# A change to a kernel

A Trainium2 kernel in raw Bass. Each change is traced through the code before it is run; then its result is given, and at the end why.

## The inputs

From the reference program:

~~~python
kernel_name = 'mk_decoder_postln_d1_seqx_r8_e7f242'
~~~

The reference program's inputs, by name, type and shape:

~~~text
x: float32 [32, 128, 128]
ctx_1024: float32 [32, 77, 128]
L0_attn_Wq: float32 [128, 128]
L0_attn_bq: float32 [128]
L0_attn_Wk: float32 [128, 128]
L0_attn_bk: float32 [128]
L0_attn_Wv: float32 [128, 128]
L0_attn_bv: float32 [128]
L0_attn_Wo: float32 [128, 128]
L0_attn_bo: float32 [128]
L0_xattn_W_Q: float32 [16, 128, 64]
L0_xattn_W_K: float32 [16, 128, 64]
L0_xattn_W_V: float32 [16, 128, 64]
L0_xattn_W_O: float32 [1024, 128]
L0_ffn_Wr: float32 [128, 8]
L0_ffn_W1: float32 [8, 128, 512]
L0_ffn_b1: float32 [8, 512]
L0_ffn_W2: float32 [8, 512, 128]
L0_ffn_b2: float32 [8, 128]
~~~

## The kernel

This version passes the check below. Parts that the changes do not touch are left out, as marked.

~~~python
from contextlib import ExitStack
import concourse.bass as bass
from concourse import mybir
ALU = mybir.AluOpType
ACT = mybir.ActivationFunctionType
AX = mybir.AxisListType
F32 = mybir.dt.float32
F32R = mybir.dt.float32r
BF16 = mybir.dt.bfloat16
I32 = mybir.dt.int32
P = 128
B = 32
PAIRS = B // 2
KEYS = 77
HEADS = 16
DK = 64
HK = HEADS * KEYS
CH = -(-HK // P)
HKP = CH * P
E = 8
F = 512
FC = F // P
EPS = 1e-5
SELF_SCALE = 1.0 / 8.0
CROSS_SCALE = 1.0 / 8.0
ROW = P + E
RING_BANKS = 4
VOT_UNITS = [(("VOT", h), "ahead") for h in range(HEADS)]
A_UNITS = [(("A", h), "prep") for h in range(HEADS)]
P2T_UNITS = [[(("P2T", e, g), "cross") for g in range(3)] for e in range(2)]
UNITS = [
# ... lines 32 to 42 left out
SLOT = [{name: k for k, (name, _) in enumerate(units)} for units in UNITS]
LEAD = {"ahead": 2, "prep": 1, "cross": 0, "post": -1}
BY_DVE = (8, 9, 10, 11)
GROUPS = [(0, 4), (4, 8), (8, CH)]
TOKENS = B * P
TOPK = max(4, -(-2 * TOKENS // E))
SB = TOPK // P
NONE = float(TOKENS)
WARM = {"start": 12, "end": 7, "context": 5, ("fold", 0, 0): 3, ("turn", 0, 1): 10, ("turn", 1, 1): 3}
ROUNDS = 15
FOUR = 0x40800000
NBIT = 21
def answer_shift(r):
    return 2 * (ROUNDS - 1 - r) - NBIT
LEFTS = sum(answer_shift(r) > 0 for r in range(ROUNDS))
def shifted_four(r):
    k = answer_shift(r)
    v = FOUR << k & 0xFFFFFFFF if k >= 0 else FOUR >> -k
    return v - (1 << 32) if v >> 31 else v
def clip(n, most):
    return max(0, min(n, most)) if isinstance(n, int) else n
def bank_of(at, name):
    return SLOT[at[1]][name] % RING_BANKS
def step_before(at):
    p, parity, nth = at
    return p - 1, 1 - parity, nth - parity
def active(step, stage):
    return stage is not None and 0 <= step + LEAD[stage] < PAIRS
def fills_before(at, name):
    p, parity, nth = at
    bank = bank_of(at, name)
    steady = not isinstance(p, int)
    first = 2 - parity if steady else p
    total = sum(active(q, stage) for q in range(-2, first) for k, (_, stage) in enumerate(UNITS[q % 2])
                if k % RING_BANKS == bank)
    total += sum(active(first, stage) for k, (_, stage) in enumerate(UNITS[parity][:SLOT[parity][name]])
                 if k % RING_BANKS == bank)
    if steady:
        each = sum(stage is not None and k % RING_BANKS == bank for units in UNITS for k, (_, stage) in enumerate(units))
        total = each * (nth - 1) + total
    return total
def by_act(c):
    return 2 if c == B // 4 - 1 else 4 - (c % 2 == 0)
def wait(eng, sem, count):
    if isinstance(count, int) and count <= 0:
        return
    eng.wait_ge(sem, count)
def wait_apart(eng, sem, count, passed):
    wait(eng, sem, count)
    if not isinstance(count, int):
        eng.sem_inc(passed, 1)
def attention_steps(eng, step):
    def at(p, parity, nth):
        steady = not isinstance(p, int)
        step(p, parity, nth, steady or p + 2 < PAIRS, steady or -1 <= p < PAIRS - 1, steady or 0 <= p < PAIRS,
             steady or p > 0)
    at(-2, 0, -1)
    at(-1, 1, 0)
    at(0, 0, 0)
    with eng.Fori(0, (PAIRS - 4) // 2) as i:
        at(2 * i + 1, 1, i + 1)
        at(2 * i + 2, 0, i + 1)
    for p in range(PAIRS - 3, PAIRS + 1):
        at(p, p % 2, (p + 1) // 2)
def decoder_layer(nc, x, ctx_1024, Wq, bq, Wk, bk, Wv, bv, Wo, bo, W_Q, W_K, W_V, W_O, Wr, W1, b1, W2, b2, out):
    ctx = ExitStack()
    with ctx:
        def sb(name, shape, dt=F32):
            return ctx.enter_context(nc.sbuf_tensor(name, shape, dt))
        def sem(name):
            return ctx.enter_context(nc.semaphore(name))
        PS = ctx.enter_context(nc.psum_tensor("PS", [P, 8, 512], F32))
# ... lines 115 to 124 left out
        xg = shared1[:, :].rearrange("p (b s n) -> p b s n", b=3, s=SB)
# ... lines 126 to 129 left out
        with ExitStack() as attention:
            def part(name, shape, dt=F32):
                return attention.enter_context(nc.sbuf_tensor(name, shape, dt))
# ... lines 133 to 135 left out
        MT = [t[:, 0:HEADS, :] for t in halves]
        NN = [t[:, HEADS:2 * HEADS, :] for t in halves]
        fin = sb("fin", [P, B, P])
        w1 = sb("w1", [P, E, F])
# ... lines 140 to 143 left out
        b2b = sb("b2b", [P, E, P])
# ... lines 145 to 165 left out
        A = shared3[:, :].rearrange("p (b n) -> p b n", b=4)
        hid = shared3[:, 0:FC * TOPK].rearrange("p (c t) -> p c t", c=FC)
        VOT = sb("VOT", [P, 4, HKP])
        VO = [t.rearrange("p (e c d) -> p e c d", e=2, c=CH)
              for t in (VOeven[:, :], shared1[:, 0:2 * HKP])]
        pc = sb("pc", [P, 2, HK])
        onehot = pc[:, :, :].rearrange("p e n -> p (e n)")[:, 0:B * P // 2].bitcast(BF16).rearrange(
            "p (b s) -> p b s", b=B)
        pn = sb("pn", [P, 2, HKP])
        ye = pn[:, :, :].rearrange("p e n -> p (e n)")[:, 0:2 * TOPK].rearrange("p (b s d) -> p b s d", b=2, s=SB)
        pT = sb("pT", [P, 2, HKP])
        xeT = pT[:, 0, 0:TOPK]
# ... lines 178 to 206 left out
        before = sb("before", [P, P], BF16)
# ... lines 208 to 217 left out
        iota = sb("iota", [P, P], I32)
        iotab = sb("iotab", [P, B], I32)
        iotap = sb("iotap", [P, 1], I32)
        pcol = sb("pcol", [P, 1])
        hot8 = sb("hot8", [P, B, SB], BF16)
        tokens = sb("tokens", [P, B, SB, 2], BF16)
        idx = sb("idx", [P, E, SB], I32)
        votflat = VOT[:, :, :].rearrange("p b n -> p (b n)")
        yb = votflat[:, 0:SB * P].rearrange("p (s d) -> p s d", s=SB)
        landed = votflat[:, SB * P:SB * P + TOKENS].rearrange("p (b d) -> p b d", b=B)
        zeros = sb("zeros", [P, 4 * P])
        stf = sb("stf", [P, B, 6])
        mvf = sb("mvf", [P, B, 2])
        vef = sb("vef", [P, B])
        rsf = sb("rsf", [P, B])
        nmf = sb("nmf", [P, B])
        self_in = sem("self_in")
# ... lines 235 to 240 left out
        consts = sem("consts")
# ... lines 242 to 290 left out
        onehot_done = sem("onehot_done")
# ... lines 292 to 298 left out
        hid_done = sem("hid_done")
        ye_full = sem("ye_full")
        ye_added = sem("ye_added")
        ye_done = sem("ye_done")
        cleared = sem("cleared")
        scattered = [sem(f"scattered{k}") for k in range(2)]
        fin_x = sem("fin_x")
        landed_in = [sem(f"landed_in{c}") for c in range(B // 4)]
        landed_added = sem("landed_added")
        fin_var = sem("fin_var")
        fin_rstd = sem("fin_rstd")
        fin_shifted = sem("fin_shifted")
        fin_done = sem("fin_done")
        fin_pool = sem("fin_pool")
        fin_dve = sem("fin_dve")
        out_done = sem("out_done")
        table = nc.dram_tensor("table", [TOKENS, ROW], F32, kind="Internal").ap()
        spread = [nc.dram_tensor(f"spread{e}", [TOKENS, P], F32, kind="Internal").ap() for e in range(E)]
        x_pairs = x.rearrange("(q e) t d -> q t e d", e=2)
        c_pairs = ctx_1024.rearrange("(q e) s d -> q s e d", e=2)
        def ring_wait_free(eng, at, name):
            wait(eng, free[bank_of(at, name)], fills_before(at, name))
        def ring_wait_full(eng, at, name):
            wait(eng, full[bank_of(at, name)], fills_before(at, name) + 1)
        def ring_wait_copied(eng, at, name):
            wait(eng, free[bank_of(at, name)], fills_before(at, name) + 1)
        HID_BANKS = (5, 6, 0)
        CONSTS = 20 + 2 * (P // E) - 1 + 3
        SETUP = ([("self", 0, 0), ("fold", 0, 0)] + [("turn", w, g) for w in range(2) for g in range(2)]
                 + [("M", 0, g) for g in range(4)] + [("turn", 2, g) for g in range(2)] + [("N", 2, g) for g in range(4)])
        def setup_wait_copied(eng, k):
            if k in DVE_UNITS:
                eng.wait_ge(setup_dve, DVE_UNITS.index(k) + 1)
            else:
                eng.wait_ge(setup_act, ACT_UNITS.index(k) + 1)
        def setup_copy(k, copy):
            kind, w, g = SETUP[k]
# ... lines 336 to 346 left out
        PRODUCTS = [k for k, (kind, _, _) in enumerate(SETUP) if kind in "MN"]
        ACT_UNITS = [k for k in range(len(SETUP)) if k in PRODUCTS or k % 2]
        DVE_UNITS = [k for k in range(len(SETUP)) if k in PRODUCTS or not k % 2]
        block = ctx.enter_context(nc.Block())
        @block.sync
        def _(sp):
            for k, w in enumerate((Wq, Wk, Wv, Wo)):
                sp.dma_start(wself[:, k, :], w).then_inc(self_in, 16)
            for k, w in enumerate((W_Q, W_K)):
                sp.dma_start(wheads[:, k, :].rearrange("m (h k) -> m h k", h=HEADS),
# ... lines 357 to 359 left out
            for k in range(2):
                sp.dma_start(cin[k][:, :, :], c_pairs[k]).then_inc(c_in[k], 16)
            sp.dma_start(won[:, :, :], W_O.rearrange("(c p) o -> p c o", p=P)).then_inc(wo_in, 16)
            sp.dma_start(xin[0][:, :, :], x_pairs[0]).then_inc(x_in[0], 16)
            def load(at, q):
                if not (isinstance(q, int) and q < 2):
                    wait_apart(sp, full[bank_of(step_before(at), "xT")], fills_before(step_before(at), "xT") + 1, passed_sp)
                    wait_apart(sp, xbo_done, at[0] + 2, passed_sp)
                parity = at[1]
                sp.dma_start(xin[1 - parity][:, :, :], x_pairs[q]).then_inc(x_in[1 - parity], 16)
            def load_context(at, q):
                at = step_before(at)
                wait_apart(sp, full[bank_of(at, "cT")], fills_before(at, "cT") + 1, passed_sp)
                for k in range(2):
                    sp.dma_start(cin[k][:, :, :], c_pairs[q + k]).then_inc(c_in[k], 16)
            def store(q, parity):
                wait_apart(sp, x2_done, 2 * q + 2, passed_sp)
                tab = table.rearrange("(q e t) d -> q t e d", e=2, t=P)
                sp.dma_start(tab[q, :, :, 0:P], x2[parity][:, :, :]).then_inc(stored[parity], 16)
            def step(p, parity, nth, ahead, prep, cross, post):
                if not isinstance(p, int) or p + 3 < PAIRS:
                    load((p, parity, nth), p + 3)
                if parity == 1 and (not isinstance(p, int) or p + 3 < PAIRS):
                    load_context((p, parity, nth), p + 3)
                if post:
                    store(p - 1, 1 - parity)
            attention_steps(sp, step)
            sp.dma_start(w1[:, :, :], W1.rearrange("e d f -> d e f")).then_inc(w1_in, 16)
            sp.dma_start(w2[:, :, :, :].rearrange("p e c d -> p (e c) d"),
                         W2.rearrange("e (c p) d -> p (e c) d", p=P)).then_inc(w2_in, 16)
            for k in range(2):
                sp.wait_ge(stored[k], 16 * PAIRS // 2)
            sp.wait_ge(gates_done, 1)
            by_token = table.rearrange("(b t) d -> t b d", t=P)
            sp.dma_start(by_token[:, :, P:ROW], gates[:, :, :]).then_inc(gates_stored, 16)
            sp.dma_start(fin[:, :, :], by_token[:, :, 0:P]).then_inc(fin_x, 16)
            for e in range(E):
                sp.wait_ge(scattered[e % 2], 16 * SB * (e // 2 + 1))
                rows = spread[e].rearrange("(b t) d -> t b d", t=P)
                for c in range(B // 4):
                    if e:
                        sp.wait_ge(landed_added, B // 4 * (e - 1) + c + 1)
                    sp.dma_start(landed[:, 4 * c:4 * c + 4, :], rows[:, 4 * c:4 * c + 4, :]).then_inc(landed_in[c], 16)
            for c in range(B // 4):
                sp.wait_ge(fin_done, sum(by_act(k) for k in range(c + 1)))
                sp.wait_ge(fin_pool, c // 2 + 1)
                if c == B // 4 - 1:
                    sp.wait_ge(fin_dve, 1)
                sp.dma_start(out.rearrange("b t d -> t b d")[:, 4 * c:4 * c + 4, :],
                             fin[:, 4 * c:4 * c + 4, :]).then_inc(out_done, 16)
            sp.wait_ge(gates_stored, 16)
            sp.wait_ge(out_done, 16 * (B // 4))
        def blocks_through(e, n):
            return 2 * e + 1 + (n if e == E - 1 else n // 4)
        def y_bank(e, h, s):
            if e == E - 1:
                return PS[:, (1, 2, 3, 4)[s], h * P:(h + 1) * P]
            return PS[:, 1 + h, s * P:(s + 1) * P]
        @block.gpsimd
        def _(pool):
# ... lines 420 to 426 left out
            pool.memset(pn[:, :, HK:HKP], 0.0).then_inc(consts, 1)
            pool.iota(iota[:, :], [[1, P]], base=0, channel_multiplier=0).then_inc(consts, 1)
            pool.iota(iotab[:, :], [[P, B]], base=0, channel_multiplier=0).then_inc(consts, 1)
            pool.iota(iotap[:, :], [[1, 1]], base=0, channel_multiplier=1).then_inc(consts, 1)
            pool.memset(three[:, 3:4], 0).then_inc(consts, 1)
            pool.iota(three[:, 0:3], [[1, 3]], base=1, channel_multiplier=0).then_inc(consts, 1)
            pool.iota(shifts[:, 0:LEFTS], [[-2, LEFTS]], base=answer_shift(0), channel_multiplier=0).then_inc(consts, 1)
            pool.iota(shifts[:, LEFTS:ROUNDS], [[2, ROUNDS - LEFTS]], base=-answer_shift(LEFTS),
                      channel_multiplier=0).then_inc(consts, 1)
# ... lines 436 to 438 left out
            pool.memset(keep[:, :, :], 1.0).then_inc(consts, 1)
            pool.memset(zeros[:, :], 0.0).then_inc(consts, 1)
            pool.memset(onesb[:, :], 1.0).then_inc(consts, 1)
            pool.wait_ge(consts, 19)
# ... lines 443 to 475 left out
            attention_steps(pool, step)
            def gather(e, first=0, end=SB):
                pool.wait_ge(idx_done, e + 1)
                if e == 0:
                    pool.wait_ge(gates_stored, 16)
                    for k in range(2):
                        pool.wait_ge(stored[k], 16 * PAIRS // 2)
                if e >= 3:
                    pool.wait_ge(ye_done, 2 * (e - 2))
                for h in range(first, end):
                    pool.indirect_dma_start(xg[:, e % 3, h, :], None, table,
                                            bass.IndirectOffsetOnAxis(ap=idx[:, e, h:h + 1], axis=0)
                                            ).then_inc(gathered[e % 3][h], 16)
            def scatter(e):
                if e == 0:
                    pool.wait_ge(cleared, 16 * E)
                for h in range(SB):
                    pool.wait_ge(ye_done, blocks_through(e, h))
                    pool.indirect_dma_start(spread[e], bass.IndirectOffsetOnAxis(ap=idx[:, e, h:h + 1], axis=0),
                                            ye[:, e % 2, h, :], None).then_inc(scattered[e % 2], 16)
            gather(0)
            gather(1)
# ... lines 498 to 504 left out
                    gather(E - 1, SB - 2, SB)
            def fin_last_batch(c):
                pool.wait_ge(fin_rstd, c + 1)
                b = 4 * c + 3
                pool.tensor_scalar(fin[:, b, :], fin[:, b, :], mvf[:, b, 0:1], rsf[:, b:b + 1],
                                   ALU.subtract, ALU.mult).then_inc(fin_pool, 1)
            for c in range(B // 4):
                pool.wait_ge(fin_var, c + 1)
                pool.tensor_tensor(rsf[:, 4 * c:4 * c + 4], vef[:, 4 * c:4 * c + 4],
                                   mhalf[:, 0:1].to_broadcast([P, 4]), ALU.pow).then_inc(fin_rstd, 1)
                if c % 2 == 0:
                    fin_last_batch(c)
        @block.scalar
        def _(act):
# ... lines 519 to 524 left out
            def set_up(dst, src, scale):
                if isinstance(dst, tuple):
                    dst = dst[0]
                act.activation(dst, src, ACT.Copy, scale=scale).then_inc(setup_act, 1)
# ... lines 529 to 531 left out
            def copy(at, name, dst, src):
                ring_wait_full(act, at, name)
                act.activation(dst, src, ACT.Copy).then_inc(free[bank_of(at, name)], 1)
            def step(p, parity, nth, ahead, prep, cross, post):
                at = (p, parity, nth)
                def bank(name):
                    return ring[bank_of(at, name)]
                def heads_copy(first, last):
                    for h in range(first, last):
                        if h in BY_DVE:
                            continue
                        name = ("A" if parity else "VOT", h)
                        copy(at, name, (A if parity else VOT)[:, :, h * KEYS:(h + 1) * KEYS],
                             bank(name)[:, 0:4 * KEYS].rearrange("p (b k) -> p b k", b=4))
                def cross_exp(e):
                    wait(act, s2_free, 2 * p + e + 1)
                    act.activation(pc[:, e, :], pc[:, e, :], ACT.Exp).then_inc(cexp_done, 1)
                def cross_pT(e):
                    for g, (a, b) in enumerate(GROUPS):
                        name = ("P2T", e, g)
                        copy(at, name, pT[:, e, a * P:b * P], bank(name)[:, 0:(b - a) * P])
                def logits_copy():
                    copy(at, "LG", logits[:, bass.ds(2 * (p - 1), 2), :].rearrange("p e n -> p (e n)"),
                         bank("LG")[:, 0:2 * E])
                def vo_copy(pair, e):
                    for g, (a, b) in enumerate(GROUPS):
                        name = ("VO", pair, e, g)
                        copy(at, name, VO[pair][:, e, a:b, :].rearrange("p c d -> p (c d)"), bank(name)[:, 0:(b - a) * P])
                def self_exp():
                    wait(act, snb_done, p + 2)
                    for e in range(2):
                        act.activation(pself[:, e, :], small[:, e * P:(e + 1) * P], ACT.Exp, bias=snb[:, e:e + 1],
                                       scale=SELF_SCALE, accum_out=ssum[:, e:e + 1]).then_inc(sexp_done, 1)
                def self_pT():
                    wait(act, self_full, 4 * (p + 1) + 2)
                    act.activation(pselfT[:, :, :].rearrange("p e t -> p (e t)"), small[:, 0:2 * P],
                                   ACT.Copy).then_inc(self_free, 1)
# ... lines 569 to 623 left out
                    vo_copy(1, 0)
                if prep:
                    wait(act, self_full, 4 * (p + 1) + 4)
                    act.activation(x1T[:, :, :].rearrange("p e t -> p (e t)"), small[:, 0:2 * P],
                                   ACT.Copy).then_inc(self_free, 1)
            act.wait_ge(small_in, 16 * 4)
            act.wait_ge(consts, 19)
            for e in range(E):
                act.dma_start(spread[e].rearrange("(p a r) d -> p a (r d)", p=P, r=4),
                              zeros[:, :].unsqueeze(1).to_broadcast([P, B // 4, 4 * P])).then_inc(cleared, 16)
            attention_steps(act, step)
            act.wait_ge(g_sub, 1)
            act.activation(gates[:, :, :], gates[:, :, :], ACT.Exp).then_inc(g_exp, 1)
            act.wait_ge(late_full, 1)
            act.activation(b1T[:, :], PS[:, 4, 0:E * FC], ACT.Copy).then_inc(late_done, 1)
            act.activation(group[:, :], PS[:, 4, P:2 * P], ACT.Copy).then_inc(late_done, 1)
            act.wait_ge(late_full, 3)
            act.activation(b2b[:, :, :].rearrange("p (a b) d -> p a (b d)", a=2), PS[:, 5:7, :],
                           ACT.Copy).then_inc(late_done, 1)
            def copy_rows(e, h):
                act.wait_ge(xeT_full, 2 * e + h + 1)
                act.activation(xeT[:, 512 * h:512 * h + 512], PS[:, 3 + h, :], ACT.Copy).then_inc(xeT_done, 1)
            for e in range(E):
                copy_rows(e, 0)
                if 0 < e < E - 1:
                    copy_rows(e, 1)
                for n in range(2 * FC):
                    h, c = divmod(n, FC)
                    if e in (0, E - 1) and n == FC:
                        copy_rows(e, 1)
                    act.wait_ge(hid_full, 2 * FC * e + n + 1)
                    act.activation(hid[:, c, 512 * h:512 * h + 512], PS[:, HID_BANKS[(2 * FC * e + n) % 3], :], ACT.Gelu,
                                   bias=b1T[:, FC * e + c:FC * e + c + 1]).then_inc(hid_done, 1)
            for c in range(B // 4):
                act.wait_ge(fin_shifted, c + 1)
                for b in range(4 * c, 4 * c + by_act(c)):
                    act.activation(fin[:, b, :], fin[:, b, :], ACT.Identity, bias=nmf[:, b:b + 1],
                                   scale=rsf[:, b:b + 1]).then_inc(fin_done, 1)
        @block.vector
        def _(dve):
# ... lines 664 to 675 left out
            def set_up(dst, src, scale):
                if isinstance(dst, tuple):
                    dve.scalar_tensor_tensor(out=dst[1], in0=src, scalar=scale, in1=dst[0].bitcast(F32),
                                             op0=ALU.mult, op1=ALU.subtract).then_inc(setup_dve, 1)
                else:
                    dve.tensor_copy(dst, src).then_inc(setup_dve, 1)
            for k in DVE_UNITS:
                dve.wait_ge(setup_full, k + 1)
                if k in PRODUCTS:
                    dve.wait_ge(setup_act, ACT_UNITS.index(k) + 1)
                setup_copy(k, set_up)
            def step(p, parity, nth, ahead, prep, cross, post):
                def second_norm(q, e, par, earlier):
                    wait(dve, rstd2, 2 * q + e + 1)
                    wait(dve, stored[par], 16 * earlier)
                    dve.tensor_scalar(x2[par][:, e, :], r2[:, e, :], mv2[:, e, 0:1], rs2[:, e:e + 1],
                                      ALU.subtract, ALU.mult).then_inc(x2_done, 1)
                def cross_max(e):
                    wait(dve, s2_full, 2 * p + e + 1)
                    s = PS[:, 0:3, :].rearrange("p a b -> p (a b)")[:, 0:HK].rearrange("p (h k) -> p h k", h=HEADS)
                    dve.tensor_reduce(cmax[:, e, :], s, AX.X, ALU.max).then_inc(cmax_done, 1)
                def cross_sub(e):
                    wait(dve, cmax_done, 2 * p + e + 1)
                    s = PS[:, 0:3, :].rearrange("p a b -> p (a b)")[:, 0:HK].rearrange("p (h k) -> p h k", h=HEADS)
                    dve.tensor_tensor(pc[:, e, :].rearrange("p (h k) -> p h k", h=HEADS), s,
                                      cmax[:, e, :].unsqueeze(2).to_broadcast([P, HEADS, KEYS]),
                                      ALU.subtract).then_inc(s2_free, 1)
                def cross_sum(e):
                    wait(dve, cexp_done, 2 * p + e + 1)
                    dve.tensor_reduce(csum[:, e, :], pc[:, e, :].rearrange("p (h k) -> p h k", h=HEADS), AX.X,
                                      ALU.add).then_inc(csum_done, 1)
                    wait(dve, csum_done, 2 * p + e + 1)
                    dve.reciprocal(crcp[:, e, :], csum[:, e, :]).then_inc(crcp_done, 1)
                at = (p, parity, nth)
                def second_stats(e):
                    name = ("AV2", e)
                    ring_wait_full(dve, at, name)
                    dve.tensor_tensor(r2[:, e, :], ring[bank_of(at, name)][:, 0:P], x1[parity][:, e, :],
                                      ALU.add).then_inc(free[bank_of(at, name)], 1)
                    ring_wait_copied(dve, at, name)
                    dve.bn_stats(st2[:, e, :], r2[:, e, :]).then_inc(ln2_steps, 1)
                    wait_apart(dve, ln2_steps, 4 * p + 2 * e + 1, passed_dve)
                    dve.bn_aggr(mv2[:, e, :], st2[:, e, :]).then_inc(ln2_steps, 1)
                    wait(dve, ln2_steps, 4 * p + 2 * e + 2)
                    dve.tensor_scalar(ve2[:, e:e + 1], mv2[:, e, 1:2], EPS, None, ALU.add).then_inc(var2, 1)
# ... lines 721 to 742 left out
                def heads_copy(first, last):
                    for h in range(first, last):
                        if h not in BY_DVE:
                            continue
                        name = ("A" if parity else "VOT", h)
                        ring_wait_full(dve, at, name)
                        dve.tensor_copy((A if parity else VOT)[:, :, h * KEYS:(h + 1) * KEYS],
                                        ring[bank_of(at, name)][:, 0:4 * KEYS].rearrange("p (b k) -> p b k", b=4)
                                        ).then_inc(free[bank_of(at, name)], 1)
# ... lines 752 to 793 left out
            links = [1]
            def link(i):
                links[0] += 1
                i.then_inc(chain, 1)
                dve.wait_ge(chain, links[0])
            ring_wait_copied(dve, (PAIRS, 0, PAIRS // 2), "LG")
            link(dve.tensor_reduce(gmax[:, :], logits[:, :, :], AX.X, ALU.max))
            dve.tensor_tensor(gates[:, :, :], logits[:, :, :], gmax[:, :].unsqueeze(2).to_broadcast([P, B, E]),
# ... lines 802 to 827 left out
            link(dve.tensor_copy(thrb[:, :], PS[:, 1, 8:8 + E]))
            g = gates[:, :, :].rearrange("p b e -> p e b")
            t = thrb[:, :].unsqueeze(2).to_broadcast([P, E, B])
            dve.tensor_tensor(taken[:, :, 0, :], g, t, ALU.is_gt)
            dve.tensor_tensor(taken[:, :, 1, :], g, t, ALU.is_equal).then_inc(taken_done, 1)
            dve.wait_ge(prefix_full, 1)
            def slots(a, z):
                flat = "p e a b -> p (e a b)"
                part = slice(2 * B * a, 2 * B * z)
                link(dve.tensor_tensor_scan(totals[:, part], keep[:, :, :].rearrange("p n b -> p (n b)")[:, part],
                                            PS[:, 3, part], 0.0, ALU.mult, ALU.add))
                link(dve.tensor_tensor(slot2[:, a:z, :, :].rearrange(flat), PS[:, 2, part], totals[:, part], ALU.add))
                link(dve.scalar_tensor_tensor(out=slot[:, a:z, :, :].rearrange(flat),
                                              in0=slot2[:, a:z, :, :].rearrange(flat), scalar=-NONE,
                                              in1=taken[:, a:z, :, :].rearrange(flat), op0=ALU.add, op1=ALU.mult))
                link(dve.scalar_tensor_tensor(out=sloti[:, a:z, :], in0=slot[:, a:z, 0, :], scalar=NONE,
                                              in1=slot[:, a:z, 1, :], op0=ALU.add, op1=ALU.add))
                dve.tensor_scalar(slotlo[:, a:z, :], sloti[:, a:z, :], P - 1, None, ALU.bitwise_and)
                link(dve.tensor_scalar(slothi[:, a:z, :], sloti[:, a:z, :], 7, None, ALU.logical_shift_right))
            def one_hots(e):
# ... lines 848 to 850 left out
                                       iota[:, 0:SB].unsqueeze(1).to_broadcast([P, B, SB]), ALU.is_equal))
                dve.tensor_tensor(tokens[:, :, :, 0], hot8[:, :, :],
                                  iotab[:, :].unsqueeze(2).to_broadcast([P, B, SB]), ALU.mult)
                dve.tensor_scalar(tokens[:, :, :, 1], hot8[:, :, :], pcol[:, 0:1], None, ALU.mult).then_inc(tokens_done, 1)
                for q in range(4):
                    b = B // 4 * q
                    dve.tensor_tensor(onehot[:, b:b + B // 4, :], iota[:, :].unsqueeze(1).to_broadcast([P, B // 4, P]),
                                      slotlo[:, e, b:b + B // 4].unsqueeze(2).to_broadcast([P, B // 4, P]),
                                      ALU.is_equal).then_inc(onehot_done, 1)
            def make_idx(e):
                dve.wait_ge(list_full, e + 1)
                with nc.allow_low_precision(reason="numbers of tokens are whole and below 2 ** 24"):
                    dve.tensor_reduce(idx[:, e, :], PS[:, 7, 0:2 * SB].rearrange("p (s a) -> p s a", a=2), AX.X,
                                      ALU.add).then_inc(idx_done, 1)
            def last_results():
                e = E - 1
                dve.wait_ge(scattered[e % 2], 16 * SB * (e // 2))
                for n in range(SB):
                    dve.wait_ge(ye_full, blocks_through(e, n))
                    dve.tensor_tensor(yb[:, n, :], y_bank(e, n // 4, n % 4), b2b[:, e, :], ALU.add).then_inc(ye_added, 1)
                    dve.wait_ge(ye_added, blocks_through(e, n))
                    dve.wait_ge(gathered[e % 3][n], 16 * (e // 3 + 1))
                    dve.tensor_scalar(ye[:, e % 2, n, :], yb[:, n, :], xg[:, e % 3, n, P + e:P + e + 1], None,
                                      ALU.mult).then_inc(ye_done, 1)
            def results(e, h):
                if e >= 2:
                    dve.wait_ge(scattered[e % 2], 16 * SB * (e // 2))
                dve.wait_ge(ye_full, 2 * e + h + 1)
                dve.tensor_tensor(yb[:, 4 * h:4 * h + 4, :], PS[:, 1 + h, :].rearrange("p (s d) -> p s d", d=P),
                                  b2b[:, e:e + 1, :].to_broadcast([P, 4, P]), ALU.add).then_inc(ye_added, 1)
                dve.wait_ge(ye_added, 2 * e + h + 1)
                for s in range(4 * h, 4 * h + 4):
                    dve.wait_ge(gathered[e % 3][s], 16 * (e // 3 + 1))
                dve.tensor_tensor(ye[:, e % 2, 4 * h:4 * h + 4, :], yb[:, 4 * h:4 * h + 4, :],
                                  xg[:, e % 3, 4 * h:4 * h + 4, P + e:P + e + 1].to_broadcast([P, 4, P]),
                                  ALU.mult).then_inc(ye_done, 1)
            def add_landed(e, first, last):
                if e == 0 and first == 0:
                    dve.wait_ge(fin_x, 16)
                for c in range(first, last):
                    dve.wait_ge(landed_in[c], 16 * (e + 1))
                    if e:
                        dve.wait_ge(landed_added, B // 4 * (e - 1) + c + 1)
                    dve.tensor_tensor(fin[:, 4 * c:4 * c + 4, :], fin[:, 4 * c:4 * c + 4, :],
                                      landed[:, 4 * c:4 * c + 4, :], ALU.add).then_inc(landed_added, 1)
            slots(0, 1)
            one_hots(0)
# ... lines 898 to 915 left out
            add_landed(E - 2, 0, B // 4)
            def fin_shift(c):
                dve.wait_ge(fin_rstd, c + 1)
                dve.scalar_tensor_tensor(out=nmf[:, 4 * c:4 * c + 4],
                                         in0=mvf[:, 4 * c:4 * c + 4, 0:1].rearrange("p b a -> p (b a)"), scalar=-1.0,
                                         in1=rsf[:, 4 * c:4 * c + 4], op0=ALU.mult, op1=ALU.mult).then_inc(fin_shifted, 1)
            add_landed(E - 1, 0, 1)
            for c in range(B // 4):
                if c + 1 < B // 4:
                    add_landed(E - 1, c + 1, c + 2)
                dve.wait_ge(landed_added, B // 4 * (E - 1) + c + 1)
                for b in range(4 * c, 4 * c + 4):
                    i = dve.bn_stats(stf[:, b, :], fin[:, b, :])
                link(i)
                for b in range(4 * c, 4 * c + 4):
                    i = dve.bn_aggr(mvf[:, b, :], stf[:, b, :])
                link(i)
                dve.tensor_scalar(vef[:, 4 * c:4 * c + 4], mvf[:, 4 * c:4 * c + 4, 1:2].rearrange("p b a -> p (b a)"), EPS,
                                  None, ALU.add).then_inc(fin_var, 1)
                if c:
                    fin_shift(c - 1)
# ... lines 937 to 942 left out
        def _(pe):
            pe.wait_ge(consts, 2)
            def keep_warm(n, bank=7):
                for _ in range(n):
                    pe.matmul(PS[:, bank, 0:P], ones[:, :], ones[:, :], start=True, stop=True)
            keep_warm(WARM["start"])
            pe.wait_ge(consts, 4)
            for k, (kind, w, g) in enumerate(SETUP):
# ... lines 951 to 969 left out
                else:
                    for w in ((0, 1) if kind == "M" else (2,)):
                        setup_wait_copied(pe, SETUP.index(("turn", w, g // 2)))
                    if kind == "N" and g == 0:
                        pe.wait_ge(wo_in, 16)
# ... lines 975 to 990 left out
                def unit(name):
                    ring_wait_free(pe, at, name)
                    return ring[bank_of(at, name)]
                def done(i, name):
                    i.then_inc(full[bank_of(at, name)], 1)
                def heads(first, last):
                    for h in range(first, last):
                        name = ("A" if parity else "VOT", h)
                        w = MT if parity else NN
                        bank = unit(name)
                        for n, (a, b) in enumerate(((0, 0), (0, 1), (1, 0))):
                            i = pe.matmul(bank[:, 0:4 * KEYS], w[a][:, h, :], cT[b][:, :],
                                          start=(n == 0), stop=(n == 2))
                        done(i, name)
                def cross_scores(e):
                    wait(pe, s2_free, 2 * p + e)
                    for n in range(3):
                        a, b = n * 512, min((n + 1) * 512, HK)
                        i = pe.matmul(PS[:, n, 0:b - a], x1T[:, e, :], A[:, 2 * parity + e, a:b], start=True, stop=True)
                    i.then_inc(s2_full, 1)
                def cross_pT(e):
                    wait(pe, pn_done, 2 * p + e + 1)
                    for g, (a, b) in enumerate(GROUPS):
                        name = ("P2T", e, g)
                        bank = unit(name)
                        for c in range(a, b):
                            i = pe.transpose(bank[:, (c - a) * P:(c - a + 1) * P], pn[:, e, c * P:(c + 1) * P], ident[:, :])
                        done(i, name)
                def cross_out(e):
                    name = ("AV2", e)
                    bank = unit(name)
                    ring_wait_copied(pe, at, ("P2T", e, 2))
                    for c in range(CH):
                        i = pe.matmul(bank[:, 0:P], pT[:, e, c * P:(c + 1) * P], VO[parity][:, e, c, :],
                                      start=(c == 0), stop=(c == CH - 1))
                    done(i, name)
                def vo_transposes(pair, e):
                    for g, (a, b) in enumerate(GROUPS):
                        name = ("VO", pair, e, g)
                        bank = unit(name)
                        for c in range(a, b):
                            i = pe.transpose(bank[:, (c - a) * P:(c - a + 1) * P],
                                             VOT[:, 2 * pair + e, c * P:(c + 1) * P], ident[:, :])
                        done(i, name)
                def router():
                    bank = unit("LG")
                    ring_wait_copied(pe, at, "x2T")
                    for e in range(2):
                        i = pe.matmul(bank[:, e * E:(e + 1) * E], x2T[:, e, :], wr[:, :], start=True, stop=True)
                    done(i, "LG")
                def x_transposes():
                    wait(pe, x_in[parity], 16 * (nth + 2 - parity))
                    bank = unit("xT")
                    for e in range(2):
                        i = pe.transpose(bank[:, e * P:(e + 1) * P], xin[parity][:, e, :], ident[:, :])
                    done(i, "xT")
                def self_scores():
                    wait(pe, self_free, 3 * (p + 1))
                    ring_wait_copied(pe, at, "QK")
                    for e in range(2):
                        i = pe.matmul(small[:, e * P:(e + 1) * P], qT[:, e, :], kT[:, e, :], start=True, stop=True)
                    i.then_inc(self_full, 1)
                def self_transposes():
                    wait(pe, sexp_done, 2 * (p + 1) + 2)
                    for e in range(2):
                        i = pe.transpose(small[:, e * P:(e + 1) * P], pself[:, e, :], ident[:, :])
                    i.then_inc(self_full, 1)
                def self_values():
                    wait(pe, self_free, 3 * (p + 1) + 1)
                    for e in range(2):
                        i = pe.matmul(small[:, e * P:(e + 1) * P], pselfT[:, e, :], vs[:, e, :], start=True, stop=True)
                    i.then_inc(self_full, 1)
# ... lines 1063 to 1176 left out
            def make_list(e):
                pe.wait_ge(tokens_done, e + 1)
                if e:
                    pe.wait_ge(idx_done, e)
                for b in range(B):
                    if b % (B // 4) == 0:
                        pe.wait_ge(onehot_done, 4 * e + b // (B // 4) + 1)
                    i = pe.matmul(PS[:, 7, 0:2 * SB], onehot[:, b, :], tokens[:, b, :, :].rearrange("p s a -> p (s a)"),
                                  start=(b == 0), stop=(b == B - 1))
                i.then_inc(list_full, 1)
            def transpose_rows(e, h):
                if e:
                    pe.wait_ge(xeT_done, 2 * (e - 1) + h + 1)
                for s in range(4):
                    pe.wait_ge(gathered[e % 3][4 * h + s], 16 * (e // 3 + 1))
                    i = pe.transpose(PS[:, 3 + h, s * P:(s + 1) * P], xg[:, e % 3, 4 * h + s, 0:P], ident[:, :])
                i.then_inc(xeT_full, 1)
            def hidden(e, h):
                pe.wait_ge(xeT_done, 2 * e + h + 1)
                for c in range(FC):
                    k = 2 * FC * e + FC * h + c
                    if k >= 3:
                        pe.wait_ge(hid_done, k - 2)
                    pe.matmul(PS[:, HID_BANKS[k % 3], :], w1[:, e, c * P:(c + 1) * P], xeT[:, 512 * h:512 * h + 512],
                              start=True, stop=True).then_inc(hid_full, 1)
            def second_layer(e, h):
                if e < E - 1:
                    pe.wait_ge(hid_done, 2 * FC * e + FC * (h + 1))
                if e == E - 1:
                    pe.wait_ge(ye_added, 2 * e)
                elif e:
                    pe.wait_ge(ye_added, 2 * (e - 1) + h + 1)
                for s in range(4):
                    if e == E - 1 and h:
                        pe.wait_ge(ye_added, blocks_through(e, s))
                    if e == E - 1 and s == 2:
                        pe.wait_ge(xeT_done, 2 * (e + 1))
                    for c in range(FC):
                        if e == E - 1 and s == 0:
                            pe.wait_ge(hid_done, 2 * FC * e + FC * h + c + 1)
                        i = pe.matmul(y_bank(e, h, s), hid[:, c, (4 * h + s) * P:(4 * h + s + 1) * P],
                                      w2[:, e, c, :], start=(c == 0), stop=(c == FC - 1))
                    if e == E - 1:
                        i.then_inc(ye_full, 1)
                if e < E - 1:
                    i.then_inc(ye_full, 1)
# ... lines 1223 to 1247 left out
_INS = ["x", "ctx_1024", "L0_attn_Wq", "L0_attn_bq", "L0_attn_Wk", "L0_attn_bk", "L0_attn_Wv", "L0_attn_bv",
        "L0_attn_Wo", "L0_attn_bo", "L0_xattn_W_Q", "L0_xattn_W_K", "L0_xattn_W_V", "L0_xattn_W_O",
        "L0_ffn_Wr", "L0_ffn_W1", "L0_ffn_b1", "L0_ffn_W2", "L0_ffn_b2"]
def kernel(**inputs):
# ... lines 1252 to 1257 left out
    for name in _INS:
        a = _np.ascontiguousarray(inputs[name])
        arrays[f"in_{name}"] = a
        args.append(nc.dram_tensor(f"in_{name}", a.shape, _mybir.dt.from_np(a.dtype), kind="ExternalInput").ap())
    args.append(nc.dram_tensor("out_x", (B, P, P), F32, kind="ExternalOutput").ap())
# ... lines 1263 to 1266 left out
~~~

## The check

Each version is built for the chip and then run in the instruction-level simulator with its race detector on. The run must end, and the outputs must be finite and agree with the reference within bounds. A version can fail by a data race, a semaphore race, a deadlock, NaN or inf, wrong values, a read of memory that it has not written, or a refusal by the build. The simulator fills memory that was never written with NaN and refuses most reads of bytes that still belong to an earlier tile.

## Change 1, to the kernel above

~~~diff
--- before.py
+++ after.py
@@ -48,6 +48,7 @@
 TOPK = max(4, -(-2 * TOKENS // E))
 SB = TOPK // P
 NONE = float(TOKENS)
+LAST_BY_POOL = (1, 3, 5)
 WARM = {"start": 12, "end": 7, "context": 5, ("fold", 0, 0): 3, ("turn", 0, 1): 10, ("turn", 1, 1): 3}
 ROUNDS = 15
 FOUR = 0x40800000
@@ -223,9 +224,8 @@
         tokens = sb("tokens", [P, B, SB, 2], BF16)
         idx = sb("idx", [P, E, SB], I32)
         votflat = VOT[:, :, :].rearrange("p b n -> p (b n)")
-        yb = votflat[:, 0:SB * P].rearrange("p (s d) -> p s d", s=SB)
-        landed = votflat[:, SB * P:SB * P + TOKENS].rearrange("p (b d) -> p b d", b=B)
-        zeros = sb("zeros", [P, 4 * P])
+        landed = votflat[:, 0:TOKENS].rearrange("p (b d) -> p b d", b=B)
+        zeros = sb("zeros", [P, 2 * P])
         stf = sb("stf", [P, B, 6])
         mvf = sb("mvf", [P, B, 2])
         vef = sb("vef", [P, B])
@@ -305,6 +305,7 @@
         fin_x = sem("fin_x")
         landed_in = [sem(f"landed_in{c}") for c in range(B // 4)]
         landed_added = sem("landed_added")
+        last_by_pool = sem("last_by_pool")
         fin_var = sem("fin_var")
         fin_rstd = sem("fin_rstd")
         fin_shifted = sem("fin_shifted")
@@ -314,6 +315,7 @@
         out_done = sem("out_done")
         table = nc.dram_tensor("table", [TOKENS, ROW], F32, kind="Internal").ap()
         spread = [nc.dram_tensor(f"spread{e}", [TOKENS, P], F32, kind="Internal").ap() for e in range(E)]
+        to_clear = [t.rearrange("(q p e) d -> q p (e d)", q=PAIRS, p=P) for t in spread]
         x_pairs = x.rearrange("(q e) t d -> q t e d", e=2)
         c_pairs = ctx_1024.rearrange("(q e) s d -> q s e d", e=2)
         def ring_wait_free(eng, at, name):
@@ -372,6 +374,9 @@
                 wait_apart(sp, full[bank_of(at, "cT")], fills_before(at, "cT") + 1, passed_sp)
                 for k in range(2):
                     sp.dma_start(cin[k][:, :, :], c_pairs[q + k]).then_inc(c_in[k], 16)
+            def clear(q):
+                for e in range(E):
+                    sp.dma_start(to_clear[e][q], zeros[:, :]).then_inc(cleared, 16)
             def store(q, parity):
                 wait_apart(sp, x2_done, 2 * q + 2, passed_sp)
                 tab = table.rearrange("(q e t) d -> q t e d", e=2, t=P)
@@ -381,8 +386,11 @@
                     load((p, parity, nth), p + 3)
                 if parity == 1 and (not isinstance(p, int) or p + 3 < PAIRS):
                     load_context((p, parity, nth), p + 3)
+                if cross:
+                    clear(p)
                 if post:
                     store(p - 1, 1 - parity)
+            sp.wait_ge(consts, 20)
             attention_steps(sp, step)
             sp.dma_start(w1[:, :, :], W1.rearrange("e d f -> d e f")).then_inc(w1_in, 16)
             sp.dma_start(w2[:, :, :, :].rearrange("p e c d -> p (e c) d"),
@@ -488,7 +496,7 @@
                                             ).then_inc(gathered[e % 3][h], 16)
             def scatter(e):
                 if e == 0:
-                    pool.wait_ge(cleared, 16 * E)
+                    pool.wait_ge(cleared, 16 * E * PAIRS)
                 for h in range(SB):
                     pool.wait_ge(ye_done, blocks_through(e, h))
                     pool.indirect_dma_start(spread[e], bass.IndirectOffsetOnAxis(ap=idx[:, e, h:h + 1], axis=0),
@@ -508,7 +516,15 @@
                 b = 4 * c + 3
                 pool.tensor_scalar(fin[:, b, :], fin[:, b, :], mvf[:, b, 0:1], rsf[:, b:b + 1],
                                    ALU.subtract, ALU.mult).then_inc(fin_pool, 1)
+            def add_last(c):
+                pool.wait_ge(landed_added, B // 4 * (E - 1))
+                pool.wait_ge(landed_in[c], 16 * E)
+                pool.tensor_tensor(fin[:, 4 * c:4 * c + 4, :], fin[:, 4 * c:4 * c + 4, :],
+                                   landed[:, 4 * c:4 * c + 4, :], ALU.add).then_inc(last_by_pool, 1)
+            add_last(LAST_BY_POOL[0])
             for c in range(B // 4):
+                if c and c - 1 in LAST_BY_POOL[:-1]:
+                    add_last(LAST_BY_POOL[LAST_BY_POOL.index(c - 1) + 1])
                 pool.wait_ge(fin_var, c + 1)
                 pool.tensor_tensor(rsf[:, 4 * c:4 * c + 4], vef[:, 4 * c:4 * c + 4],
                                    mhalf[:, 0:1].to_broadcast([P, 4]), ALU.pow).then_inc(fin_rstd, 1)
@@ -627,10 +643,6 @@
                     act.activation(x1T[:, :, :].rearrange("p e t -> p (e t)"), small[:, 0:2 * P],
                                    ACT.Copy).then_inc(self_free, 1)
             act.wait_ge(small_in, 16 * 4)
-            act.wait_ge(consts, 19)
-            for e in range(E):
-                act.dma_start(spread[e].rearrange("(p a r) d -> p a (r d)", p=P, r=4),
-                              zeros[:, :].unsqueeze(1).to_broadcast([P, B // 4, 4 * P])).then_inc(cleared, 16)
             attention_steps(act, step)
             act.wait_ge(g_sub, 1)
             act.activation(gates[:, :, :], gates[:, :, :], ACT.Exp).then_inc(g_exp, 1)
@@ -831,6 +843,8 @@
             dve.tensor_tensor(taken[:, :, 0, :], g, t, ALU.is_gt)
             dve.tensor_tensor(taken[:, :, 1, :], g, t, ALU.is_equal).then_inc(taken_done, 1)
             dve.wait_ge(prefix_full, 1)
+            columns = PS[:, 7, P:2 * P].bitcast(I32)
+            link(dve.tensor_copy(columns, iota[:, :]))
             def slots(a, z):
                 flat = "p e a b -> p (e a b)"
                 part = slice(2 * B * a, 2 * B * z)
@@ -854,7 +868,7 @@
                 dve.tensor_scalar(tokens[:, :, :, 1], hot8[:, :, :], pcol[:, 0:1], None, ALU.mult).then_inc(tokens_done, 1)
                 for q in range(4):
                     b = B // 4 * q
-                    dve.tensor_tensor(onehot[:, b:b + B // 4, :], iota[:, :].unsqueeze(1).to_broadcast([P, B // 4, P]),
+                    dve.tensor_tensor(onehot[:, b:b + B // 4, :], columns.unsqueeze(1).to_broadcast([P, B // 4, P]),
                                       slotlo[:, e, b:b + B // 4].unsqueeze(2).to_broadcast([P, B // 4, P]),
                                       ALU.is_equal).then_inc(onehot_done, 1)
             def make_idx(e):
@@ -867,21 +881,22 @@
                 dve.wait_ge(scattered[e % 2], 16 * SB * (e // 2))
                 for n in range(SB):
                     dve.wait_ge(ye_full, blocks_through(e, n))
-                    dve.tensor_tensor(yb[:, n, :], y_bank(e, n // 4, n % 4), b2b[:, e, :], ALU.add).then_inc(ye_added, 1)
+                    y = y_bank(e, n // 4, n % 4)
+                    dve.tensor_tensor(y, y, b2b[:, e, :], ALU.add).then_inc(ye_added, 1)
                     dve.wait_ge(ye_added, blocks_through(e, n))
                     dve.wait_ge(gathered[e % 3][n], 16 * (e // 3 + 1))
-                    dve.tensor_scalar(ye[:, e % 2, n, :], yb[:, n, :], xg[:, e % 3, n, P + e:P + e + 1], None,
+                    dve.tensor_scalar(ye[:, e % 2, n, :], y, xg[:, e % 3, n, P + e:P + e + 1], None,
                                       ALU.mult).then_inc(ye_done, 1)
             def results(e, h):
                 if e >= 2:
                     dve.wait_ge(scattered[e % 2], 16 * SB * (e // 2))
                 dve.wait_ge(ye_full, 2 * e + h + 1)
-                dve.tensor_tensor(yb[:, 4 * h:4 * h + 4, :], PS[:, 1 + h, :].rearrange("p (s d) -> p s d", d=P),
-                                  b2b[:, e:e + 1, :].to_broadcast([P, 4, P]), ALU.add).then_inc(ye_added, 1)
+                y = PS[:, 1 + h, :].rearrange("p (s d) -> p s d", d=P)
+                dve.tensor_tensor(y, y, b2b[:, e:e + 1, :].to_broadcast([P, 4, P]), ALU.add).then_inc(ye_added, 1)
                 dve.wait_ge(ye_added, 2 * e + h + 1)
                 for s in range(4 * h, 4 * h + 4):
                     dve.wait_ge(gathered[e % 3][s], 16 * (e // 3 + 1))
-                dve.tensor_tensor(ye[:, e % 2, 4 * h:4 * h + 4, :], yb[:, 4 * h:4 * h + 4, :],
+                dve.tensor_tensor(ye[:, e % 2, 4 * h:4 * h + 4, :], y,
                                   xg[:, e % 3, 4 * h:4 * h + 4, P + e:P + e + 1].to_broadcast([P, 4, P]),
                                   ALU.mult).then_inc(ye_done, 1)
             def add_landed(e, first, last):
@@ -919,11 +934,14 @@
                 dve.scalar_tensor_tensor(out=nmf[:, 4 * c:4 * c + 4],
                                          in0=mvf[:, 4 * c:4 * c + 4, 0:1].rearrange("p b a -> p (b a)"), scalar=-1.0,
                                          in1=rsf[:, 4 * c:4 * c + 4], op0=ALU.mult, op1=ALU.mult).then_inc(fin_shifted, 1)
-            add_landed(E - 1, 0, 1)
+            dve.wait_ge(landed_added, B // 4 * (E - 1))
             for c in range(B // 4):
-                if c + 1 < B // 4:
-                    add_landed(E - 1, c + 1, c + 2)
-                dve.wait_ge(landed_added, B // 4 * (E - 1) + c + 1)
+                if c in LAST_BY_POOL:
+                    dve.wait_ge(last_by_pool, LAST_BY_POOL.index(c) + 1)
+                else:
+                    dve.wait_ge(landed_in[c], 16 * E)
+                    link(dve.tensor_tensor(fin[:, 4 * c:4 * c + 4, :], fin[:, 4 * c:4 * c + 4, :],
+                                           landed[:, 4 * c:4 * c + 4, :], ALU.add))
                 for b in range(4 * c, 4 * c + 4):
                     i = dve.bn_stats(stf[:, b, :], fin[:, b, :])
                 link(i)
@@ -1203,9 +1221,9 @@
                 if e < E - 1:
                     pe.wait_ge(hid_done, 2 * FC * e + FC * (h + 1))
                 if e == E - 1:
-                    pe.wait_ge(ye_added, 2 * e)
+                    pe.wait_ge(ye_done, 2 * e)
                 elif e:
-                    pe.wait_ge(ye_added, 2 * (e - 1) + h + 1)
+                    pe.wait_ge(ye_done, 2 * (e - 1) + h + 1)
                 for s in range(4):
                     if e == E - 1 and h:
                         pe.wait_ge(ye_added, blocks_through(e, s))
~~~

### Trace

1. Hunks in the diff's order.
 - `LAST_BY_POOL = (1, 3, 5)`: chunk numbers of the last expert's add.
 - `yb` goes, `landed` moves to `votflat[:, 0:TOKENS]`, `zeros` shrinks to 256 columns.
 - New semaphore `last_by_pool`; new DRAM views `to_clear`.
 - SP gains `clear(q)`, a call under `if cross`, and `sp.wait_ge(consts, 20)`.
 - `scatter(0)` waits `16 * E * PAIRS` on `cleared`.
 - Pool gains `add_last`.
 - ACT loses its clearing loop and `act.wait_ge(consts, 19)`.
 - DVE copies `iota` into `PS[:, 7, P:2 * P]` as `columns`, and the one-hot compare reads it.
 - `last_results` and `results` add the bias in place in PSUM (banks 1 to 4, and 1 to 2).
 - The last add on DVE is split between DVE and Pool.
 - `second_layer` waits on `ye_done` instead of `ye_added` at entry.

2. Shapes of the clear. TOKENS is 4096, which is 16 x 128 x 2, so `to_clear[e][q]` is [128, 256], matching `zeros[:, :]`. The 16 values of q cover all 4096 rows. `cross` holds for p = 0, then six loop trips give p = 1..12, then 13, 14, 15: 16 calls. Eight DMAs each give 128 DMAs x 16 = 2048, equal to `16 * E * PAIRS`. Only the full total is waited on, so mixed DMA completions cannot satisfy it early. `scatter(e)` for e > 0 follows on Pool's queue. This closes.

3. Who fills `zeros` before SP reads it? `pool.memset(zeros[:, :], 0.0).then_inc(consts, 1)` precedes `onesb` and `pool.wait_ge(consts, 19)`. The removed ACT wait used 19 for the same buffer; 20 is not weaker. `CONSTS` is 20 + 32 - 1 + 3 = 54, so 20 lies inside the total. The 20th increment is in a left-out line. Does SP block something it must feed? The attention weight loads, `cin` and `xin[0]` are issued before the wait, and nothing printed makes the constants depend on a later SP load.

4. The removed ACT wait: does ACT read other constants? Its printed attention work reads ring banks, `pc`, `small` and `snb`, each under its own wait. Closed for the printed lines; the rest of `step` is left out.

5. `landed` at 0..4095 of VOT's 4 x 1280 = 5120 columns. VOT's readers are the `vo_transposes`; the first landed load follows `scattered[0]` reaching 128, long after attention. With `yb` gone nothing else printed uses those columns. Closed.

6. The last add. `landed_added` now ends at 8 x 7 = 56. SP's greatest wait is 8 x 6 + 7 + 1 = 56, so it is met. `add_last(c)` waits 56, so DVE's e = 6 adds to `fin` are complete, and `landed_in[c]` 128, the eighth load. DVE waits the same for its own chunks, and `link` orders its add before `bn_stats`.

7. Can Pool and DVE deadlock at the tail? Pool does chunk 1, then waits `fin_var` 1, which DVE reaches from chunk 0 alone. DVE at c = 1 waits `last_by_pool` 1, already given. Pool enters c = 2 after `fin_var` 2, adds chunk 3 (`last_by_pool` 2), then waits `fin_var` 3; DVE's c = 2 needs only `fin_rstd` 2 at its `fin_shift(1)`. Pool at c = 4 adds chunk 5, and DVE at c = 5 waits 3. No cycle. Pool normalises only batches of even chunks, so it never rereads a chunk it added.

8. Operand legality. Int32 and fp32 writes to PSUM are 4-byte writes, legal for VectorE. The Trainium skill's PSUM page allows a VectorE instruction at most one tensor input from PSUM; `y` with `b2b`, `y` with `xg`, and `columns` with `slotlo` each have one. `columns` is written under `link` before any one-hot reads it. `make_list` and the default `keep_warm` write columns 0..15 and 0..127 of bank 7, so columns 128..255 keep their bytes; `start` clears bits over the bank, not data.

9. Is bank 7 free of two engines at once? The Trainium skill's PSUM page says TensorE writing and VectorE reading one bank and quadrant together raise a collision even at disjoint columns. `one_hots(e)` now makes four `tensor_tensor` reads of `columns`, bank 7, all partitions, each ending with `onehot_done`. `make_list(e)` waits `onehot_done, 4 * e + b // (B // 4) + 1` per quarter. For e = 0: at count 1 PE starts b = 0..7, writing `PS[:, 7, 0:2 * SB]`, while DVE goes on to quarter 1 and reads bank 7. Does DVE wait on PE between quarters? The loop `for q in range(4)` is printed in full and contains no wait. So PE's b = 0..7 matmuls and DVE's second, third and fourth reads are unordered, and so on for every expert. Before the change the compare read `iota` in SBUF, so bank 7 had no reader then.

10. The in-place bias. For e < 7, `results` reads `y` again after `ye_added`; PE's next write of bank 1 + h waits `ye_done` 2(e-1)+h+1, which follows that read. Good. At e = 7 entry PE waits `ye_done` 14, covering both halves of all earlier experts.

11. The second half of the last expert: `if e == E - 1 and h: pe.wait_ge(ye_added, blocks_through(e, s))`. For s = 0 that is 15, the increment of the in-place add of n = 0. DVE then runs `tensor_scalar(ye..., y, ...)`, reading bank 1 columns 0..127, only after the same 15. PE may at that moment write bank 1 columns 128..255. Does another wait order them? `hid_done` comes from ACT's Gelu and does not pass through that DVE read. So banks 1 to 4 meet the same conflict. The old wait was enough because the second DVE instruction then read `yb` in SBUF; its presence between disjoint column ranges shows that banks had to be kept apart here.

12. Weighing. The clear, the moved `landed`, the Pool split and the counts all close. Bank 7 is shared by DVE reads and PE writes with nothing ordering them from the first expert on, by construction of the quarter-wise handshake; banks 1 to 4 repeat it in the last expert. The bytes are disjoint, so wrong values are not expected from the data itself, and the only way through is a check that looks at bytes and not banks. The forecast is a PSUM bank conflict, met first in `one_hots(0)` against `make_list(0)`.

Verdict before the run: it fails with a data race (chance of passing: 23 in 100).

### Result

The version failed with a data race.

~~~text
PsumBankConflict: PSUM bank conflict (core 0): PE WRITE(PS) and the earlier DVE READ(PS) both use PSUM bank 7, partitions 0-31, and nothing orders them: the earlier instruction is DVE instruction #694 and engine PE is only synchronized with DVE instructions through #691.
Prior Instruction I-2731 : DVE TensorTensor out=[dt.bfloat16@pc_set+3072:[[4928, 128], [1, 1024]]] in=[dt.int32@PS_set+3712:[[4096, 128], [0, 8], [1, 128]], dt.int32@slotlo_set+24:[[256, 128], [1, 8], [0, 128]]] op=AluOpType.is_equal  update:S[onehot_done]++1
Current Instruction I-4794 :  PE Matmult wait:S[onehot_done]>=1 out=[dt.float32@PS_set+3584:[[4096, 128], [1, 16]]] in=[dt.bfloat16@tokens_set:[[512, 128], [1, 16]], dt.bfloat16@pc_set:[[4928, 128], [1, 128]]] start_tensor_calc=True stop_tensor_calc=False tile_size=(128, 128) tile_position=(0, 0) 
~~~

## Trying a fix

Step 9 found this fault: DVE #694 is the fourth quarter's `columns` read (`slotlo` offset 24), while PE's `onehot_done>=1` covers only #691, the first. PE needs all four. Step 11's same slip in banks 1 to 4 needs `ye_done`.

~~~diff
--- before.py
+++ after.py
@@ -1197,7 +1197,6 @@
                 if e:
                     pe.wait_ge(idx_done, e)
+                pe.wait_ge(onehot_done, 4 * e + 4)
                 for b in range(B):
-                    if b % (B // 4) == 0:
-                        pe.wait_ge(onehot_done, 4 * e + b // (B // 4) + 1)
                     i = pe.matmul(PS[:, 7, 0:2 * SB], onehot[:, b, :], tokens[:, b, :, :].rearrange("p s a -> p (s a)"),
                                   start=(b == 0), stop=(b == B - 1))
@@ -1227,5 +1226,5 @@
                 for s in range(4):
                     if e == E - 1 and h:
-                        pe.wait_ge(ye_added, blocks_through(e, s))
+                        pe.wait_ge(ye_done, blocks_through(e, s))
                     if e == E - 1 and s == 2:
                         pe.wait_ge(xeT_done, 2 * (e + 1))
~~~

Count `4 * e + 4` puts PE's list after all four reads, and those need nothing from that list. The next expert's reads likely follow `list_full`, since `onehot` and `tokens` have one buffer. In the last expert `ye_done` reaches 15 + s right after DVE's second read of bank s + 1, without waiting for PE's second half. A left-out matmul into bank 7, or a later conflict that the first one hid, is the remaining risk; a pass is likelier. Chance of passing: 82 in 100.

The patched version passed the check.

The run confirms that four quarters before PE's list settle bank 7, and the build and simulator accept the rest; it was not run on a chip. The `ye_done` hunk was not tested alone. The patch cures the fault and gives up the overlap of PE's first list matmuls with DVE's later quarters. That the next expert's compares follow `list_full` was a marked guess about left-out lines.

## Why change 1 failed

The deciding rule is on the Trainium skill's PSUM page: a TensorE write and a VectorE read in one bank and quadrant at once collide even at disjoint columns, with wrong data. The passing kernel compared against `iota` in SBUF. Its printed DVE read of the bank, in `make_idx`, is ordered by `list_full` and `idx_done`. On the chip the kernel would meet that collision when the two overlap (not run).

The trace in hindsight. The real cause was reached, and step 9 decided it. One clause of step 9 is false: bank 7 did have a reader before the change, since `make_idx` reads `PS[:, 7, 0:2 * SB]` on DVE. That read is ordered, so the conclusion stands.

Step 11 named a second fault: 2 x 7 + 1 + 0 = 15 on `ye_added` does not cover the second DVE read of `y`. The failing run stopped before it, and the patched version replaces that wait with `ye_done`, so no run showed this fault by itself.

Step 3's 20th increment and step 4's remaining ACT reads rested on left-out lines. The patched version keeps both changes in those places, so the check settles them in the simulator only. Step 12's doubt about a byte-only check is settled: between two engines in PSUM, the checker works by bank and 32-partition quadrant.

To carry over. When a VectorE operand moves from SBUF into PSUM, list every access that TensorE or ScalarE makes to that bank in the same 32-partition quadrants, and ask whether a wait keeps it apart from each VectorE access, even where the bytes differ: a handshake that lets PE write there after the first of several reads no longer suffices.
